# A change to a kernel

A Trainium2 kernel in raw Bass. Each change is traced through the code before it is run; then its result is given, and at the end why.

## The kernel

This version passes the check below. Parts that the changes do not touch are left out, as marked.

~~~python
from contextlib import ExitStack
import concourse.bass as bass
from concourse import mybir
ALU = mybir.AluOpType
ACT = mybir.ActivationFunctionType
F32 = mybir.dt.float32
F32R = mybir.dt.float32r
I8 = mybir.dt.int8
I32 = mybir.dt.int32
AX = mybir.AxisListType
P = 128
SEQ = 256
D = 128
HEADS, DH = 16, 64
PAIRS = HEADS // 2
CH = HEADS * DH
E, DFF = 8, 512
FB = DFF // P
EPS = 1e-5
GT = 512
LOGIT_MIN = -3.5
LEVELS = [16, 8, 4, 2, 1]
MID, S32, S64, S128 = 0, SEQ, SEQ + SEQ // 2, 2 * SEQ
VER = 5 * SEQ // 2
NEG = -3.0e38
def build(nc, x, w_in, w_out, b_in, b_v, cols, alpha, alpha_row, w1, w2, w_router, out):
    T = x.shape[0]
    NT = T // P
    G = T // GT
    TG = GT // P
    NB = GT // SEQ
    outer = ExitStack()
    with outer:
        def sb(name, shape, dt=F32, ctx=outer):
            return ctx.enter_context(nc.sbuf_tensor(name, shape, dt))
        def sem(name, ctx=outer):
            return ctx.enter_context(nc.semaphore(name))
# ... lines 38 to 52 left out
def attention(nc, sb_, sem_, x, w_in, w_out, b_in, b_v, cols, alpha, alpha_row, w1, w2, w_router,
# ... lines 54 to 56 left out
    with ctx:
        def sb(name, shape, dt=F32):
            return sb_(name, shape, dt, ctx)
        def sem(name):
            return sem_(name, ctx)
# ... lines 62 to 65 left out
        STG, CHUNK = 2, 512
# ... lines 67 to 106 left out
        ring = ctx.enter_context(nc.psum_tensor("ring", [P, 2, 512], F32))
        sc = ctx.enter_context(nc.psum_tensor("sc", [P, NB, 2, 512], F32))
        ps_o = ctx.enter_context(nc.psum_tensor("ps_o", [P, 512], F32))
        ps_y = ctx.enter_context(nc.psum_tensor("ps_y", [P, 512], F32))
# ... lines 111 to 161 left out
        FIRST = len(chunks)
# ... lines 163 to 183 left out
        LAST_USES = len(body_uses) + 1
# ... lines 185 to 187 left out
        def use_of(kind, own=True):
            if not own:
                return ahead + start_uses.index(kind)
            return LAST_USES - 1 if kind == ("last_y",) else body_uses.index(kind)
        def full_at(i, g):
            return i // 2 + 1 if g is None else len(start_uses) // 2 + g * (len(body_uses) // 2) + i // 2 + 1
        def read_by(kind, g):
            if kind[0] == "turn_z":
                return xn_raw, g + 1
            if kind[0] == "v":
                return v_ready, 2 * TG * g + kind[1] + 1
            if kind[0] == "turn_y":
                return y_read, 1 + g + 1
            _, p, j = kind
            return (raw_ready, 2 * (PAIRS * g + p) + j + 1) if j < 2 else (gate_ready, PAIRS * g + p + 1)
        block = ctx.enter_context(nc.Block())
        @block.sync
        def _(sp):
            xv = x.rearrange("(t p) d -> p t d", p=P)
            def rows_in(g):
                sp.dma_start(x_all[:, g * TG:(g + 1) * TG, :], xv[:, g * TG:(g + 1) * TG, :])\
                  .then_inc(x0_in if g == 0 else x_loaded, 16)
            rows_in(0)
            small = [(col[:], cols), (bi[:], b_in), (bv[:], b_v.to_broadcast([P, CH])), (al_row, alpha_row),
                     (wr_sb[:], w_router)]
            for n, (src, _, _, c) in enumerate(chunks):
                if n == FIRST:
                    for g in range(1, G):
                        rows_in(g)
                if n in staged and staged.index(n) >= STG:
                    sp.wait_ge(lo_done, staged[staged.index(n) - STG] + 1)
                sp.dma_start(landing[n], src[:, c:c + CHUNK]).then_inc(arrival[n][0], 16)
                if n < len(small):
                    sp.dma_start(*small[n]).then_inc(small_in, 16)
        @block.gpsimd
        def _(pool):
            nc.gpsimd.memset(ident[:], 1.0).then_inc(mask_ready, 1)
            nc.gpsimd.memset(causal, 1.0).then_inc(mask_ready, 1)
            pool.wait_ge(mask_ready, 2)
            nc.gpsimd.affine_select(out=ident[:], in_=ident[:], compare_op=ALU.is_equal, fill=0.0, base=0,
                                    pattern=[[1, P]], channel_multiplier=-1).then_inc(ident_ready, 1)
            for t in (0, 2):
                nc.gpsimd.affine_select(out=causal[:, t, :], in_=causal[:, t, :], compare_op=ALU.is_ge, fill=0.0,
                                        base=0, pattern=[[1, P]], channel_multiplier=-1).then_inc(mask_ready, 1)
            nc.gpsimd.iota(it[:, 0, :], pattern=[[1, P]], base=0, channel_multiplier=0).then_inc(iota_ready, 1)
            nc.gpsimd.iota(it[:, 1, :], pattern=[[0, P]], base=0, channel_multiplier=1).then_inc(iota_ready, 1)
            nc.gpsimd.memset(a_sb[:], 0.0).then_inc(zeros_ready, 1)
            for n, (_, hi, lo, c) in enumerate(chunks):
                h, l = hi[:, c:c + CHUNK], lo[:, c:c + CHUNK]
                if n < FIRST:
                    pool.wait_ge(hi_done, n + 1)
                else:
                    pool.wait_ge(*arrival[n])
                    nc.gpsimd.tensor_copy(h, landing[n]).then_inc(ffn_split, 1)
                    pool.wait_ge(ffn_split, n - FIRST + 1)
                nc.gpsimd.tensor_tensor(l, landing[n], h.bitcast(F32), ALU.subtract).then_inc(lo_done, 1)
        @block.scalar
        def _(act):
            act.dma_start(al[:], alpha).then_inc(al_in, 16)
            def high(n):
                _, hi, _, c = chunks[n]
                act.wait_ge(*arrival[n])
                nc.scalar.activation(hi[:, c:c + CHUNK], landing[n], ACT.Copy).then_inc(hi_done, 1)
            def deviations(g, which):
                act.wait_ge(stats_done, 2 * g + which + 1)
                nc.scalar.activation(std[:], mv[:, :, 1], ACT.Sqrt, bias=eps_col[:, 0:1])\
                  .then_inc(std_done, 1)
            def rows_of(buf, g, t):
                return buf[:, bass.ds(g * TG + t, 1), :].rearrange("p a d -> p (a d)")
            def normalised(dst, src, g, rstd_, shift_):
                act.sem_inc(scale_turn, 1)
                for t in range(TG):
                    last = nc.scalar.activation(dst(t), rows_of(src, g, t), ACT.Identity, bias=shift_[:, t:t + 1],
                                                scale=rstd_[:, t:t + 1])
                return last
            def write_u(g):
                act.wait_ge(scale_ready, 2 * g + 1)
                normalised(lambda t: rows_of(u_all, g, t), x_all, g, rstd, shift).then_inc(u_ready, 1)
            def write_z(g):
                act.wait_ge(scale_ready, 2 * g + 2)
                normalised(lambda t: z[:, t, :], u_all, g, rstd, shift).then_inc(z_ready, 1)
            def filled(i, g):
                act.wait_ge(ring_full[i % 2], full_at(i, g))
                return ring[:, i % 2, :]
            def xn_out(g, i, at):
                src = filled(i, at)
                nc.scalar.activation(xn_hi[:], src, ACT.Identity, bias=col[:, 2:3], scale=col[:, 1:2])
                nc.scalar.activation(xn[:], src, ACT.Identity, bias=col[:, 2:3], scale=col[:, 1:2])\
                  .then_inc(xn_raw, 1)
            def evac_qk(p, g, uses, at):
                for j, dst in enumerate((q_raw, k_raw)):
                    src = filled(uses[j], at)
                    act.wait_ge(ver_ready, 2 * (PAIRS * g + p) + j + 1)
                    nc.scalar.activation(dst[:], src, ACT.Identity, bias=bi[:, j, p:p + 1]).then_inc(raw_ready, 1)
            def evac_gate(p, g, uses, at):
                src = filled(uses[2], at)
                act.wait_ge(og_ready, PAIRS * g + p + 1)
                nc.scalar.activation(gate[:, p % 2, :], src, ACT.Silu, bias=bi[:, 2, p:p + 1])\
                  .then_inc(gate_ready, 1)
            def uses_of(p, own=True):
                return [use_of(("proj", p, j), own) for j in range(3)]
# ... lines 289 to 341 left out
        def _(pe):
            def three(dst, w_hi, w_lo, x_hi, x_lo, start=True, stop=True):
                nc.tensor.matmul(dst, w_hi, x_hi, start=start, stop=False)
                nc.tensor.matmul(dst, w_hi, x_lo, start=False, stop=False)
                return nc.tensor.matmul(dst, w_lo, x_hi, start=False, stop=stop)
            def at(i, before=None):
                if before:
                    pe.wait_ge(*before)
                return ring[:, i % 2, :], ring_full[i % 2]
            def turn(dst, full, src):
                for t in range(TG):
                    mm = nc.tensor.transpose(dst[:, t * P:(t + 1) * P], src[:, t * P:(t + 1) * P], ident[:])
                mm.then_inc(full, 1)
            def value(use, bank):
                dst, full = bank
                h, t = divmod(use, TG)
                rows, c = slice(t * P, (t + 1) * P), slice(h * 512, (h + 1) * 512)
                three(dst, xn_hi[:, rows], xn_lo[:, rows], wi_hi[:, 3, c], wi_lo[:, 3, c]).then_inc(full, 1)
            def proj(p, j, bank):
                dst, full = bank
                c = slice(p * P, (p + 1) * P)
                three(dst, wi_hi[:, j, c], wi_lo[:, j, c], xn_hi[:], xn_lo[:]).then_inc(full, 1)
            z_flat = z[:].rearrange("p t d -> p (t d)")
            def body(g, last, levels):
                R = 1 + len(levels)
                def claim(kind, own=True):
                    i = use_of(kind, own)
                    if i == 0:
                        before = gate_ready, PAIRS * g + 1
                    elif i == 1:
                        before = y_read, g + 1
                    else:
                        before = read_by(body_uses[i - 2], g + 1 if i - 2 >= ahead else g)
                    return at(i, before)
                def diagonal(p, b, r, c0):
                    h = slice(r * DH, (r + 1) * DH)
                    for t in range(2):
                        mm = nc.tensor.matmul(sc[:, b, r, 2 * t * P:2 * t * P + P],
                                              kv[h, p % 2, b, c0 + t * P:c0 + (t + 1) * P],
                                              qv[h, p % 2, b, c0 + t * P:c0 + (t + 1) * P],
                                              start=True, stop=True)
                    return mm
# ... lines 384 to 402 left out
                def finer(p):
                    n = PAIRS * g + p
                    for i, L in enumerate(levels):
                        pe.wait_ge(lv_ready, len(levels) * n + i + 1)
                        for b in range(NB):
                            pe.wait_ge(a_ready, 2 * R * n + 2 * (i + 1) + b + 1)
                            for r in range(2):
                                mm = diagonal(p, b, r, S32)
                            mm.then_inc(sc_done, 1)
# ... lines 412 to 431 left out
                def project_out(p):
                    n = PAIRS * g + p
                    pe.wait_ge(og_ready, 2 + n + 1)
                    three(ps_y[:], wo_hi[:, p, :], wo_lo[:, p, :], og_hi[:], og_lo[:], start=(p == 0),
                          stop=(p == PAIRS - 1)).then_inc(wo_done, 1)
# ... lines 437 to 473 left out
            def groups(levels):
                pe.sem_inc(sc_done, 2 * (1 + len(levels)) + 1)
                with pe.Fori(0, G - 1) as g:
                    body(g, False, levels)
                body(G - 1, True, levels)
            def start_claim(i):
                return at(i, read_by(start_uses[i - 2], 0) if i >= 2 else None)
# ... lines 481 to 487 left out
            for j in range(3):
                pe.wait_ge(lo_done, 2 + j)
                proj(0, j, start_claim(1 + TG + j))
            pe.sem_inc(out_done, 2)
            pe.sem_inc(wo_done, 1)
            pe.wait_ge(narrow_ready, 1)
            small_logit = pe.value_load(narrow[0:1, 0:1], min_val=0, max_val=1)
# ... lines 495 to 499 left out
        def _(dve):
            step = [0]
            def chain(ins):
                step[0] += 1
                ins.then_inc(dve_step, 1)
                dve.wait_ge(dve_step, step[0])
            def rows_of(buf, g, t):
                return buf[:, bass.ds(g * TG + t, 1), :].rearrange("p a d -> p (a d)")
            def moments(src, g, mv_, link):
                dve.sem_inc(norm_turn, 1)
                for t in range(TG):
                    last = nc.vector.bn_stats(stats[:, t, :], rows_of(src, g, t))
                link(last)
                dve.sem_inc(norm_turn, 1)
                for t in range(TG):
                    last = nc.vector.bn_aggr(mv_[:, t, :], stats[:, t, :])
                return last
            def scales(mv_, std_, rstd_, shift_, link):
                link(nc.vector.reciprocal(rstd_[:], std_[:]))
                return nc.vector.scalar_tensor_tensor(out=shift_[:], in0=mv_[:, :, 0], scalar=-1.0, in1=rstd_[:],
                                                      op0=ALU.mult, op1=ALU.mult)
            def rows_a(g, link):
                if link is not chain:
                    dve.wait_ge(z_ready, g)
                moments(x_all, g, mv, link).then_inc(stats_done, 1)
            def rows_b(g, link):
                dve.wait_ge(std_done, 2 * g + 1)
                scales(mv, std, rstd, shift, link).then_inc(scale_ready, 1)
            def rows_c(g, link):
                dve.wait_ge(u_ready, g + 1)
                moments(u_all, g, mv, link).then_inc(stats_done, 1)
            def rows_d(g, link):
                r = bass.ds(g * TG, TG)
                link(nc.vector.tensor_tensor(x_all[:, r, :], x_all[:, r, :], u_all[:, r, :], ALU.add))
                dve.wait_ge(std_done, 2 * g + 2)
                scales(mv, std, rstd, shift, link).then_inc(scale_ready, 1)
            def split_xn(g):
                dve.wait_ge(xn_raw, g + 1)
                nc.vector.tensor_tensor(xn_lo[:], xn[:], xn_hi[:].bitcast(F32), ALU.subtract).then_inc(xn_ready, 1)
            def filled(i, g):
                dve.wait_ge(ring_full[i % 2], full_at(i, g))
                return ring[:, i % 2, :]
            def value_out(use, src):
                h, t = divmod(use, TG)
                c = slice(h * 512, (h + 1) * 512)
                nc.vector.tensor_tensor(v_sb[:, t, c], src, bv[:, c], ALU.add).then_inc(v_ready, 1)
            def doubled(ks):
                for k in ks:
                    a_k = pow_up[:, :, k:k + 1].to_broadcast([P, PAIRS, k])
                    nc.vector.tensor_tensor(pow_up[:, :, k + 1:2 * k + 1], pow_up[:, :, 1:k + 1], a_k, ALU.mult)
                    chain(nc.vector.tensor_tensor(pow_dn[:, :, 128 - 2 * k:128 - k], pow_dn[:, :, 128 - k:128],
                                                  a_k, ALU.mult))
            dve.sem_inc(ver_ready, 2)
            dve.sem_inc(a_ready, 2)
            dve.sem_inc(o_read, 1)
            dve.sem_inc(y_read, 1)
            dve.sem_inc(og_ready, 2)
            nc.vector.memset(eps_col[:], EPS).then_inc(eps_ready, 1)
            nc.vector.memset(pow_up[:, :, 0], 1.0)
# ... lines 559 to 582 left out
            def groups(levels):
                R = 1 + len(levels)
                def decayed(dst, raw, p, odd, tab_mid, tab):
                    def spans(L):
                        return raw[:].rearrange("c (b n o l) -> c b n o l", b=NB, o=2, l=L)[:, :, :, odd, :]
# ... lines 588 to 602 left out
                def up(p, L):
                    return pow_up[:, p:p + 1, 0:L]
                def down(p, L):
                    return pow_dn[:, p:p + 1, P - L:P]
                def versions_q(p, g):
                    n = PAIRS * g + p
                    dve.wait_ge(sc_done, 2 * R * n + 1)
                    dve.wait_ge(raw_ready, 2 * n + 1)
                    decayed(qv, q_raw, p, 1, mid_q, up).then_inc(ver_ready, 1)
                def versions_k(p, g):
                    n = PAIRS * g + p
                    dve.wait_ge(raw_ready, 2 * n + 2)
                    decayed(kv, k_raw, p, 0, mid_k, down).then_inc(ver_ready, 1)
                def versions(p, g):
                    versions_q(p, g)
                    versions_k(p, g)
                def keep(b, i):
                    m = mask[:, i, :, :].rearrange("p t q -> p (t q)").unsqueeze(1)
                    dve.sem_inc(keep_turn, 1)
                    nc.vector.copy_predicated(a_sb[:, b, :, :], m.to_broadcast([P, 2, 3 * P]),
                                              sc[:, b, :, 0:3 * P]).then_inc(a_ready, 1)
                def level(dst, p, tab, L):
                    return nc.vector.tensor_tensor(
                        dst[:, p % 2, :, S32:S32 + SEQ].rearrange("c b (n l) -> c b n l", l=L),
                        dst[:, p % 2, :, MID:MID + SEQ].rearrange("c b (n l) -> c b n l", l=L),
                        tab(p, L).unsqueeze(1).to_broadcast([P, NB, SEQ // L, L]), ALU.mult)
                def masked(p, g):
                    n = PAIRS * g + p
                    for b in range(NB):
                        dve.wait_ge(sc_done, 2 * R + 1 + 2 * R * n + b + 1)
                        dve.wait_ge(out_done, 2 * n + b + 1)
                        keep(b, 0)
                    for i, L in enumerate(levels):
                        level(qv, p, up, L)
                        level(kv, p, down, L).then_inc(lv_ready, 1)
                        for b in range(NB):
                            dve.wait_ge(sc_done, 2 * R + 1 + 2 * R * n + 2 * (i + 1) + b + 1)
                            keep(b, 1 + i)
                def gated(p, g):
                    n = PAIRS * g + p
                    dve.wait_ge(out_done, 2 + 2 * n + 2)
                    dve.wait_ge(gate_ready, n + 1)
                    nc.vector.tensor_tensor(og[:], ps_o[:], gate[:, p % 2, :], ALU.mult).then_inc(o_read, 1)
                    dve.wait_ge(o_read, 1 + n + 1)
                    dve.wait_ge(wo_done, n + 1)
                    nc.vector.tensor_copy(og_hi[:], og[:]).then_inc(og_raw, 1)
                    dve.wait_ge(og_raw, n + 1)
                    nc.vector.tensor_tensor(og_lo[:], og[:], og_hi[:].bitcast(F32), ALU.subtract)\
                      .then_inc(og_ready, 1)
                def first_scores(g):
                    versions_k(0, g)
                    dve.wait_ge(lo_done, FIRST)
                    versions(1, g)
                    value_out(TG, filled(use_of(("v", TG)), g))
                    masked(0, g)
                STEPS = 7
                def body(g, last):
                    done = [0]
                    def link(ins):
                        done[0] += 1
                        ins.then_inc(u_step, 1)
                        dve.wait_ge(u_step, STEPS * g + done[0])
                    for p in range(1, PAIRS):
                        if 2 <= p < PAIRS - 1:
                            versions(p + 1, g)
                        if not last and p in (2, 3, 4, 5):
                            if p == 2:
                                dve.wait_ge(x_loaded, 16 * (G - 1))
                            (rows_a, rows_b, rows_c, rows_d)[p - 2](g + 1, link)
                        masked(p, g)
                        if p < TG:
                            value_out(TG + p, filled(use_of(("v", TG + p)), g))
                        if p == PAIRS - 1 and not last:
                            for t in range(TG):
                                value_out(t, filled(use_of(("v", t), False), g))
                        gated(p, g)
                        if p == PAIRS - 2 and not last:
                            split_xn(g + 1)
                    if not last:
                        versions_q(0, g + 1)
                    src = filled(use_of(("last_y",) if last else ("turn_y",)), g)
                    r = bass.ds(g * TG, TG)
                    nc.vector.tensor_tensor(x_all[:, r, :], src.rearrange("p (t d) -> p t d", t=TG),
                                            x_all[:, r, :], ALU.add).then_inc(y_read, 1)
                    dve.wait_ge(y_read, 1 + g + 1)
                    if not last:
                        first_scores(g + 1)
                    moments(x_all, g, mv3, link).then_inc(stats3_done, 1)
                    if not last:
                        gated(0, g + 1)
                        versions(2, g + 1)
                    dve.wait_ge(std3_done, g + 1)
                    scales(mv3, std3, rstd3, shift3, link).then_inc(scale3_ready, 1)
                    assert done[0] == (2 if last else STEPS), done
                versions_q(0, 0)
                first_scores(0)
                gated(0, 0)
                versions(2, 0)
                with dve.Fori(0, G - 1) as g:
                    body(g, False)
                body(G - 1, True)
            def general_masks():
                nc.vector.tensor_copy(mask[:, 0, :, :], causal)
                nc.vector.memset(mask[:, 1:, 1, :], 0)
                dve.wait_ge(iota_ready, 2)
                apart, test = y_sb[:, 2 * P:3 * P], y_sb[:, 3 * P:4 * P]
                xor = og[:, 3 * P:4 * P].bitcast(I32)
                chain(nc.vector.tensor_tensor(xor, it[:, 0, :], it[:, 1, :], ALU.bitwise_xor))
                chain(nc.vector.tensor_copy(apart, xor))
                for i, L in enumerate(LEVELS):
                    chain(nc.vector.tensor_scalar(test, apart, float(L), None, ALU.is_ge))
                    chain(nc.vector.scalar_tensor_tensor(out=test, in0=apart, scalar=float(2 * L), in1=test,
                                                         op0=ALU.is_lt, op1=ALU.mult))
                    for t in (0, 2):
                        last = nc.vector.tensor_tensor(mask[:, 1 + i, t, :], test, causal[:, t, :], ALU.mult)
                    chain(last)
                chain(nc.vector.tensor_scalar(test, apart, 32.0, None, ALU.is_ge))
                chain(nc.vector.scalar_tensor_tensor(out=test, in0=apart, scalar=0.0, in1=test,
                                                     op0=ALU.is_equal, op1=ALU.add))
                for t in (0, 2):
                    last = nc.vector.tensor_tensor(mask[:, 0, t, :], test, causal[:, t, :], ALU.mult)
                chain(last)
            small_logit = dve.value_load(narrow[0:1, 0:1], min_val=0, max_val=1)
            before_masks = step[0]
            with dve.If(small_logit):
                general_masks()
                groups(LEVELS)
            with dve.Else():
                step[0] = before_masks
                chain(nc.vector.tensor_copy(mask[:, 0, :, :], causal))
                groups([])
def experts(nc, sb_, sem_, out, x_all, u_all, ident, ffn_w, wr_sb, NT, G, TG):
    T = NT * P
    HR = 4
    K = E * FB
    ctx = ExitStack()
    with ctx:
        def sb(name, shape, dt=F32):
            return sb_(name, shape, dt, ctx)
        def sem(name):
            return sem_(name, ctx)
        xt = sb("xt", [P, T])
        xt_hi = sb("xt_hi", [P, T], F32R)
        xt_lo = sb("xt_lo", [P, T], F32R)
        lg = sb("lg", [P, NT, E])
        ex = sb("ex", [P, NT, E])
        cand = sb("cand", [P, NT, E])
        first = sb("first", [P, NT, E])
        second = sb("second", [P, NT, E])
        rest = sb("rest", [P, NT, E])
        red = sb("red", [P, NT])
        rank = sb("rank", [P, E])
        gates = sb("gates", [P, NT, 64], F32R)
        gates_t = sb("gates_t", [64, T], F32R)
        pick_f = sb("pick_f", [64, E, P])
        pick = sb("pick", [64, E, P], F32R)
        h = sb("h", [P, 2, GT])
        h_hi = sb("h_hi", [P, HR, GT], F32R)
        h_lo = sb("h_lo", [P, HR, GT], F32R)
        gb = sb("gb", [P, 2, GT])
        part = sb("part", [P, GT])
        acc = sb("acc", [P, GT])
        ps = ctx.enter_context(nc.psum_tensor("ps", [P, 8, 512], F32))
        Y, GB, TR = 4, 6, 7
        dve_step2 = sem("dve_step2")
        turned = sem("turned")
        xt_ready = sem("xt_ready")
        xt_high_ready = sem("xt_high_ready")
        xt_split = sem("xt_split")
        logits_done = sem("logits_done")
        centred = sem("centred")
        exp_done = sem("exp_done")
        rank_ready = sem("rank_ready")
        pick_ready = sem("pick_ready")
        pick_split = sem("pick_split")
        gates_ready = sem("gates_ready")
        gates_turned = sem("gates_turned")
        gates_t_ready = sem("gates_t_ready")
        h_full = sem("h_full")
        h_act = sem("h_act")
        h_split = sem("h_split")
        y_step = sem("y_step")
        gb_full = sem("gb_full")
        gb_turn = sem("gb_turn")
        gb_ready = sem("gb_ready")
        y_used = sem("y_used")
        acc_step = sem("acc_step")
        acc_turned = sem("acc_turned")
        out_ready = sem("out_ready")
        out_sent = sem("out_sent")
        block = ctx.enter_context(nc.Block())
        @block.sync
        def _(sp):
            ov = out.rearrange("(t p) d -> p t d", p=P)
            for g in range(G):
                sp.wait_ge(out_ready, g + 1)
                sp.dma_start(ov[:, g * TG:(g + 1) * TG, :], x_all[:, g * TG:(g + 1) * TG, :]).then_inc(out_sent, 16)
            sp.wait_ge(out_sent, 16 * G)
        @block.gpsimd
        def _(pool):
            for e in range(E):
                last = nc.gpsimd.memset(rank[:, e:e + 1], float(E - e))
            last.then_inc(rank_ready, 1)
            nc.gpsimd.memset(pick_f[:], 1.0).then_inc(pick_ready, 1)
            pool.wait_ge(pick_ready, 1)
            for k in range(2):
                rows = slice(32 * k, 32 * k + 32)
                nc.gpsimd.affine_select(out=pick_f[rows, :, :], in_=pick_f[rows, :, :], compare_op=ALU.is_equal,
                                        fill=0.0, base=0, pattern=[[-1, E], [0, P]],
                                        channel_multiplier=1).then_inc(pick_ready, 1)
        LAG = 2
        AHEAD_PE, AHEAD = 4, 6
        @block.scalar
        def _(act):
            def xt_high(g):
                nc.scalar.activation(xt_hi[:, g * GT:(g + 1) * GT], ps[:, g, :], ACT.Copy).then_inc(xt_high_ready, 1)
            for g in range(G):
                act.wait_ge(turned, g + 1)
                if g == 0:
                    xt_high(g)
                nc.scalar.activation(xt[:, g * GT:(g + 1) * GT], ps[:, g, :], ACT.Copy).then_inc(xt_ready, 1)
            act.wait_ge(centred, 1)
            nc.scalar.activation(ex[:], lg[:], ACT.Exp).then_inc(exp_done, 1)
            def block_out(k, g):
                n = K * g + k
                k = k % K
                act.wait_ge(h_full, n + 1)
                act.wait_ge(h_split, n + 1)
                nc.scalar.activation(h[:, k % 2, :], ps[:, k % HR, :], ACT.Silu).then_inc(h_act, 1)
                act.wait_ge(y_step, n + 1)
                nc.scalar.activation(h_hi[:, k % HR, :], ps[:, k % HR, :], ACT.Silu).then_inc(h_act, 1)
            def gates_out(m):
                act.wait_ge(gb_full, m + 1)
                act.wait_ge(y_used, m + 1)
            def expert_gates(k, g):
                e = k % K // FB
                gates_out(E * g + k // FB)
                nc.scalar.activation(gb[:, e % 2, :], ps[:, GB, :], ACT.Copy).then_inc(gb_ready, 1)
            for k in range(HR):
                block_out(k, 0)
            for g in range(G):
                act.wait_ge(gates_turned, g + 1)
                nc.scalar.activation(gates_t[:, g * GT:(g + 1) * GT], ps[0:64, (GB, TR)[g % 2], :], ACT.Copy)\
                  .then_inc(gates_t_ready, 1)
            act.sem_inc(gb_ready, 1)
            for k in range(HR, AHEAD):
                block_out(k, 0)
            expert_gates(FB - 1, 0)
            def body(g, last):
                for k in range(AHEAD, K if last else K + AHEAD):
                    block_out(k, g)
                    if k % FB == FB - 1:
                        expert_gates(k, g)
            with act.Fori(0, G - 1) as g:
                body(g, False)
            body(G - 1, True)
        @block.tensor
        def _(pe):
            def three(dst, w_hi, w_lo, x_hi, x_lo, start=True, stop=True):
                nc.tensor.matmul(dst, w_hi, x_hi, start=start, stop=False)
                nc.tensor.matmul(dst, w_hi, x_lo, start=False, stop=False)
                return nc.tensor.matmul(dst, w_lo, x_hi, start=False, stop=stop)
            def cols(g):
                return bass.ds(g * GT, GT)
            def hidden(k, g):
                g = g + k // K
                k = k % K
                e, f = divmod(k, FB)
                three(ps[:, k % HR, :], ffn_w[0][:, e, f, :], ffn_w[1][:, e, f, :], xt_hi[:, cols(g)],
                      xt_lo[:, cols(g)]).then_inc(h_full, 1)
            def spread_gates(k, g):
                g = g + k // K
                e = k % K // FB
                pe.wait_ge(gb_ready, E * g + e + 1)
                pe.sem_inc(gb_turn, 1)
                nc.tensor.matmul(ps[:, GB, :], pick[:, e, :], gates_t[:, cols(g)], start=True, stop=True)\
                  .then_inc(gb_full, 1)
            def back(k, g):
                g = g + k // K
                k = k % K
                e, f = divmod(k, FB)
                if f == 0:
                    pe.wait_ge(y_used, E * g + e + 1)
                pe.wait_ge(h_split, 2 + K * g + k + 1)
                three(ps[:, Y + e % 2, :], ffn_w[2][:, e, f, :], ffn_w[3][:, e, f, :], h_hi[:, k % HR, :],
                      h_lo[:, k % HR, :], start=(f == 0), stop=(f == FB - 1)).then_inc(y_step, 1)
            for g in range(G):
                for t in range(TG):
                    mm = nc.tensor.transpose(ps[:, g, t * P:(t + 1) * P], u_all[:, g * TG + t, :], ident[:])
                mm.then_inc(turned, 1)
            for g in range(G):
                pe.wait_ge(xt_ready, g + 1)
                for t in range(g * TG, (g + 1) * TG):
                    mm = nc.tensor.matmul(ps[:, TR, t * E:(t + 1) * E], xt[:, t * P:(t + 1) * P], wr_sb[:],
                                          start=True, stop=True)
            mm.then_inc(logits_done, 1)
            pe.sem_inc(y_step, HR)
            pe.wait_ge(xt_split, 1)
            for k in range(LAG):
                hidden(k, 0)
            for k in range(LAG):
                hidden(k + LAG, 0)
                back(k, 0)
            pe.wait_ge(gates_ready, 1)
            for g in range(G):
                if g >= 2:
                    pe.wait_ge(gates_t_ready, g - 1)
                for t in range(TG):
                    mm = nc.tensor.transpose(ps[0:64, (GB, TR)[g % 2], t * P:(t + 1) * P],
                                             gates[:, g * TG + t, :].bitcast(F32), ident[:])
                mm.then_inc(gates_turned, 1)
            for k in range(LAG, AHEAD_PE):
                hidden(k + LAG, 0)
                back(k, 0)
            pe.wait_ge(gates_t_ready, G)
            pe.wait_ge(pick_split, 1)
            spread_gates(FB - 1, 0)
            pe.wait_ge(xt_split, G)
            def body(g, last):
                for k in range(AHEAD_PE, K if last else K + AHEAD_PE):
                    if k + LAG < K or not last:
                        hidden(k + LAG, g)
                        if (k + LAG) % FB == FB - 1:
                            spread_gates(k + LAG, g)
                    back(k, g)
                pe.wait_ge(acc_step, E * (g + 1))
                for t in range(TG):
                    mm = nc.tensor.transpose(ps[:, TR, t * P:(t + 1) * P], acc[:, t * P:(t + 1) * P], ident[:])
                mm.then_inc(acc_turned, 1)
            with pe.Fori(0, G - 1) as g:
                body(g, False)
            body(G - 1, True)
        @block.vector
        def _(dve):
            step = [0]
            def chain(ins):
                step[0] += 1
                ins.then_inc(dve_step2, 1)
                dve.wait_ge(dve_step2, step[0])
            dve.wait_ge(rank_ready, 1)
            nc.vector.memset(gates[:].bitcast(F32), 0.0)
            dve.wait_ge(pick_ready, 3)
            nc.vector.tensor_copy(pick[:], pick_f[:]).then_inc(pick_split, 1)
            def split_xt(g):
                cols = slice(g * GT, (g + 1) * GT)
                dve.wait_ge(xt_ready, g + 1)
                if g == 0:
                    dve.wait_ge(xt_high_ready, 1)
                else:
                    chain(nc.vector.tensor_copy(xt_hi[:, cols], xt[:, cols]))
                nc.vector.tensor_tensor(xt_lo[:, cols], xt[:, cols], xt_hi[:, cols].bitcast(F32), ALU.subtract)\
                  .then_inc(xt_split, 1)
            def low(k, g):
                n = K * g + k
                k = k % K
                dve.wait_ge(h_act, 2 * n + 2)
                nc.vector.tensor_tensor(h_lo[:, k % HR, :], h[:, k % 2, :], h_hi[:, k % HR, :].bitcast(F32),
                                        ALU.subtract).then_inc(h_split, 1)
            dve.sem_inc(h_split, 2)
            dve.sem_inc(y_used, 2)
            split_xt(0)
            def wide(a):
                return a[:].unsqueeze(2).to_broadcast([P, NT, E])
            ranks = rank[:].unsqueeze(1).to_broadcast([P, NT, E])
            def largest(src, hot):
                chain(nc.vector.tensor_reduce(red[:], src, AX.X, ALU.max))
                chain(nc.vector.tensor_tensor(cand[:], src, wide(red), ALU.is_equal))
                chain(nc.vector.tensor_tensor(cand[:], cand[:], ranks, ALU.mult))
                chain(nc.vector.tensor_reduce(red[:], cand[:], AX.X, ALU.max))
                chain(nc.vector.tensor_tensor(hot[:], cand[:], wide(red), ALU.is_equal))
            dve.wait_ge(logits_done, 1)
            logits = ps[:, TR, 0:NT * E].rearrange("p (t e) -> p t e", e=E)
            chain(nc.vector.tensor_reduce(red[:], logits, AX.X, ALU.max))
            nc.vector.tensor_tensor(lg[:], logits, wide(red), ALU.subtract).then_inc(centred, 1)
            dve.wait_ge(centred, 1)
            largest(lg[:], first)
            low(0, 0)
            chain(nc.vector.scalar_tensor_tensor(out=rest[:], in0=first[:], scalar=NEG, in1=lg[:], op0=ALU.mult,
                                                 op1=ALU.add))
            largest(rest[:], second)
            low(1, 0)
            chain(nc.vector.tensor_tensor(first[:], first[:], second[:], ALU.add))
            dve.wait_ge(exp_done, 1)
            chain(nc.vector.tensor_tensor(first[:], first[:], ex[:], ALU.mult))
            chain(nc.vector.tensor_reduce(red[:], first[:], AX.X, ALU.add))
            chain(nc.vector.reciprocal(red[:], red[:]))
            chain(nc.vector.tensor_tensor(first[:], first[:], wide(red), ALU.mult))
            chain(nc.vector.tensor_copy(gates[:, :, 0:E], first[:]))
            nc.vector.tensor_tensor(gates[:, :, 32:32 + E], first[:], gates[:, :, 0:E].bitcast(F32),
                                    ALU.subtract).then_inc(gates_ready, 1)
            for k in range(2, HR):
                low(k, 0)
            for g in range(1, G):
                split_xt(g)
            for k in range(HR, AHEAD):
                low(k, 0)
            def gather(g, e):
                m = E * g + e
                dve.wait_ge(y_step, HR + FB * (m + 1))
                dve.wait_ge(gb_ready, 1 + m + 1)
                y = ps[:, Y + e % 2, :]
                if e == 0:
                    nc.vector.tensor_tensor(acc[:], y, gb[:, e % 2, :], ALU.mult).then_inc(y_used, 1)
                    dve.wait_ge(y_used, 2 + m + 1)
                    dve.sem_inc(acc_step, 1)
                else:
                    nc.vector.tensor_tensor(part[:], y, gb[:, e % 2, :], ALU.mult).then_inc(y_used, 1)
                    dve.wait_ge(y_used, 2 + m + 1)
                    nc.vector.tensor_tensor(acc[:], acc[:], part[:], ALU.add).then_inc(acc_step, 1)
                    dve.wait_ge(acc_step, m + 1)
            def body(g, last):
                for k in range(AHEAD, K if last else K + AHEAD):
                    low(k, g)
                    if k % FB == AHEAD % FB:
                        gather(g, (k - AHEAD) // FB)
                if last:
                    gather(g, E - 1)
                dve.wait_ge(acc_turned, g + 1)
                rows = bass.ds(g * TG, TG)
                nc.vector.tensor_tensor(x_all[:, rows, :], ps[:, TR, :].rearrange("p (t d) -> p t d", t=TG),
                                        x_all[:, rows, :], ALU.add).then_inc(out_ready, 1)
            with dve.Fori(0, G - 1) as g:
                body(g, False)
            body(G - 1, True)
def kernel(**inputs):
    import numpy as np
    import concourse.bacc as bacc
    from concourse.bass_utils import run_bass_kernel_spmd
    a = {k.replace("L0_attn_", "").replace("L0_ffn_", ""): np.asarray(v) for k, v in inputs.items()}
    by_channel = lambda v: v.reshape(PAIRS, P).T
    arrays = {
        "x": a["x"].reshape(-1, D),
        "w_in": np.concatenate([a[n].T for n in ("WQ", "WK", "Wg", "WV")], axis=1),
        "w_out": a["WO"].T.reshape(PAIRS, P, D).transpose(1, 0, 2).reshape(P, CH),
        "b_in": np.stack([by_channel(a[n]) for n in ("bQ", "bK", "bg")], axis=1),
        "b_v": a["bV"].reshape(1, CH),
        "cols": np.stack([a["bO"], a["ln_gamma"], a["ln_beta"]], axis=1),
        "alpha": by_channel(a["alpha_logit"].reshape(-1)),
        "alpha_row": a["alpha_logit"].reshape(1, CH),
        "w1": a["W1"].transpose(2, 0, 1).reshape(D, E * DFF),
        "w2": a["W2"].reshape(E, D, FB, P).transpose(3, 0, 2, 1).reshape(P, E * DFF),
        "w_router": a["Wr"].T,
    }
    arrays = {f"in_{k}": np.ascontiguousarray(v) for k, v in arrays.items()}
    nc = bacc.Bacc("TRN2", target_bir_lowering=False, num_devices=1)
    args = [nc.dram_tensor(n, v.shape, mybir.dt.from_np(v.dtype), kind="ExternalInput").ap()
            for n, v in arrays.items()]
    out = nc.dram_tensor("out_0", arrays["in_x"].shape, F32, kind="ExternalOutput").ap()
    build(nc, *args, out)
    r = run_bass_kernel_spmd(nc, [arrays], core_ids=[0])
    return r.results[0]["out_0"].reshape(a["x"].shape)
~~~

## The check

Each version is built for the chip and then run in the instruction-level simulator with its race detector on. The run must end, and the outputs must be finite and agree with the reference within bounds. A version can fail by a data race, a semaphore race, a deadlock, NaN or inf, wrong values, a read of memory that it has not written, or a refusal by the build. The simulator fills memory that was never written with NaN and refuses most reads of bytes that still belong to an earlier tile.

## Change 1, to the kernel above

~~~diff
--- before.py
+++ after.py
@@ -810,7 +810,7 @@
                 nc.gpsimd.affine_select(out=pick_f[rows, :, :], in_=pick_f[rows, :, :], compare_op=ALU.is_equal,
                                         fill=0.0, base=0, pattern=[[-1, E], [0, P]],
                                         channel_multiplier=1).then_inc(pick_ready, 1)
-        LAG = 2
+        LAG = 3
         AHEAD_PE, AHEAD = 4, 6
         @block.scalar
         def _(act):
@@ -890,17 +890,18 @@
                 for t in range(TG):
                     mm = nc.tensor.transpose(ps[:, g, t * P:(t + 1) * P], u_all[:, g * TG + t, :], ident[:])
                 mm.then_inc(turned, 1)
+            pe.sem_inc(y_step, HR)
+            pe.wait_ge(xt_split, 1)
+            for k in range(LAG):
+                hidden(k, 0)
             for g in range(G):
                 pe.wait_ge(xt_ready, g + 1)
                 for t in range(g * TG, (g + 1) * TG):
                     mm = nc.tensor.matmul(ps[:, TR, t * E:(t + 1) * E], xt[:, t * P:(t + 1) * P], wr_sb[:],
                                           start=True, stop=True)
             mm.then_inc(logits_done, 1)
-            pe.sem_inc(y_step, HR)
-            pe.wait_ge(xt_split, 1)
-            for k in range(LAG):
-                hidden(k, 0)
-            for k in range(LAG):
+            EARLY = 2
+            for k in range(EARLY):
                 hidden(k + LAG, 0)
                 back(k, 0)
             pe.wait_ge(gates_ready, 1)
@@ -911,7 +912,7 @@
                     mm = nc.tensor.transpose(ps[0:64, (GB, TR)[g % 2], t * P:(t + 1) * P],
                                              gates[:, g * TG + t, :].bitcast(F32), ident[:])
                 mm.then_inc(gates_turned, 1)
-            for k in range(LAG, AHEAD_PE):
+            for k in range(EARLY, AHEAD_PE):
                 hidden(k + LAG, 0)
                 back(k, 0)
             pe.wait_ge(gates_t_ready, G)
~~~

### Trace

1. The diff, in order.
   - Hunk 1: `LAG` goes from 2 to 3. It sets how far `hidden` runs ahead of `back` over the `HR = 4` ring in PSUM banks 0 to 3, and when `spread_gates` is issued.
   - Hunk 2: `pe.sem_inc(y_step, HR)`, `pe.wait_ge(xt_split, 1)` and the first `hidden` loop (now k = 0, 1, 2) move ahead of the logits loop with its `xt_ready` waits. `EARLY = 2` bounds the next loop.
   - Hunk 3: the loop after the gate transposes starts at `EARLY`, so it still runs k = 2, 3.

2. Does `LAG = 3` still reuse ring banks safely? `hidden(k + 3)` writes bank (k + 3) % 4, last used by `hidden(k - 1)`. Just before it, `back(k - 1)` ran `pe.wait_ge(h_split, 2 + K * g + k + 1)`, which with k - 1 asks for `low(k - 1)`. That `low` waited `h_act >= 2 * n + 2`, after both ACT reads of the bank. For k = 4, `hidden(7)` takes bank 3 after `back(3)` needed h_split 6, meaning lows 0 to 3. For k = 35, `hidden(38)` takes bank 2 after `back(34)`. The ring is safe in steady state.

3. Does the earlier `spread_gates` deadlock? In the body it fires at k = 4, with `hidden(7)`, e = 1, and asks gb_ready 2. ACT gives one by `sem_inc` and one by `expert_gates(FB - 1, 0)`, after `block_out(5, 0)`. That needs h_full 6 and y_step 6. `hidden(5)` is issued at k = 2, and the 4 credits plus backs 0 and 1 give 6. Later, k = 28 asks gb_ready 8, needing expert_gates(6), which follows block_out(27); hidden 27 is out by then, and y_used asks only gather(5). At k = 32 the index 35 becomes e = 0 of the next group. The last group skips k + 3 >= 32. No cycle appears.

4. Do the prologue counts agree? `hidden` covers 0 to 2, then 3 and 4 with backs 0 and 1, then 5 and 6 with backs 2 and 3. The body begins at k = 4 with hidden 7, so none is skipped. DVE runs low(0) and low(1) before `gates_ready`, enough for those two backs. ACT's `block_out(3, 0)` finds hidden(3) issued before the gates wait. This agrees.

5. What does the moved block lose? Formerly, before `hidden(0, 0)`, the PE had run `pe.wait_ge(xt_ready, g + 1)` for every g. Now it has only `pe.wait_ge(xt_split, 1)`. The operands of hidden(0..2) are `xt_hi` and `xt_lo` columns of group 0, and `split_xt(0)` waits `xt_ready >= 1` and `xt_high_ready >= 1` before raising xt_split. The reads are covered.

6. Are the destinations covered? The transposes write `ps[:, g, t * P:(t + 1) * P]`, so group 1's turned data sits in bank 1 and group 2's, if present, in bank 2. ACT reads them by `nc.scalar.activation(xt[:, g * GT:(g + 1) * GT], ps[:, g, :], ACT.Copy).then_inc(xt_ready, 1)`. `three(ps[:, k % HR, :], ...)` for `hidden(1, 0)` writes bank 1 with `start=True`, and `hidden(2, 0)` bank 2.
   On ACT: turned 1, xt_high(0), xt(0) raising xt_ready to 1, turned 2, xt(1) raising it to 2. DVE needs only xt_ready 1 to raise xt_split to 1. So xt_split 1 says that bank 0 was evacuated and says nothing of bank 1. The PE then issues hidden(0) and hidden(1) with no further wait; the wait for xt_ready 2 now comes after them.

7. Could another edge order ACT's read of bank 1? `turned` runs from PE to ACT, the wrong way. `h_full` is raised by the matmuls and waited on by ACT only in `block_out`, later in its stream. The other DVE waits before xt_split, `rank_ready` and `pick_ready`, come from GpSimd. No edge runs from xt(1) to hidden(1). ACT's copy of 512 columns may be running during the write. The Trainium skill's PSUM page says that TensorE writing while ScalarE reads the same bank and quadrant is a collision that hardware does not arbitrate, and that the reader mostly gets wrong data.

8. Does this depend on G? The assignment of T is not printed, but the loops `Fori(0, G - 1)`, the loads for g from 1 to G - 1, and `if g >= 2` are written for several groups. With G at least 2, bank 1 suffices; with G = 4, banks 1 and 2 are both exposed. Bank 3 is not, since `hidden(3, 0)` follows the xt_ready loop.

9. Remaining place: logits in bank 7 now follow the hidden matmuls in banks 0 to 2, so they do not overlap. The gate transposes into banks 6 and 7 still follow `gates_ready`, which follows DVE's logits reads. These hold.

10. Weighing: ring reuse and semaphore counts survive the larger lag. The moved block drops the protection of bank 1 (and 2) against ACT's pending copies, unordered on every schedule. If timing favours ACT the values may still be right, but the detector should report the unordered pair first. The forecast is a PSUM data race between `hidden(1, 0)` and ACT's copy of group 1.

Verdict before the run: it fails with a data race (chance of passing: 4 in 100).

### Result

The version failed with a data race.

~~~text
PsumBankConflict: PSUM bank conflict (core 0): PE WRITE(ps) and the earlier Activation READ(ps) both use PSUM bank 1, partitions 0-31, and nothing orders them: the earlier instruction is Activation instruction #184 and engine PE is only synchronized with Activation instructions through #183.
Prior Instruction I-7004 : ACT Activation wait:S[turned]>=2 out=[dt.float32@xt_set+512:[[2048, 128], [1, 512]]] in=[dt.float32@ps_set+512:[[4096, 128], [1, 512]], 0, 1, 0] func=ActivationFunctionType.Copy  update:S[xt_ready]++1
Current Instruction I-7502 :  PE Matmult out=[dt.float32@ps_set+512:[[4096, 128], [1, 512]]] in=[dt.float32r@xt_hi_set:[[2048, 128], [1, 512]], dt.float32r@w1_hi_set+128:[[4096, 128], [1, 128]]] start_tensor_calc=True stop_tensor_calc=False tile_size=(128, 128) tile_position=(0, 0) 
~~~

## Trying a fix

Step 6 found this. ACT's copy of PSUM bank 1, instruction #184, waits for `turned` 2 and raises `xt_ready` to 2; PE, synchronised only through #183, starts `hidden(1, 0)` there. The moved loop needs `xt_ready` 2 before bank 1 and 3 before bank 2.

~~~diff
--- before.py
+++ after.py
@@ -894,4 +894,5 @@
             pe.wait_ge(xt_split, 1)
             for k in range(LAG):
+                pe.wait_ge(xt_ready, min(k + 1, G))
                 hidden(k, 0)
             for g in range(G):
~~~

Counts 1, 2 and 3 order each early write after ACT's copy of that bank; `xt_split` also covers the extra read of bank 0, and `hidden(3, 0)` still follows all copies. No cycle arises, since those copies need only `turned`, whose transposes PE has already issued. The early matmuls and the larger lag remain. The remaining risk is a race or a count in the `LAG = 3` steady state, which the first fault hid, but the recounted ring and gate waits close. Chance of passing: 91 in 100.

The patched version passed the check.

The pass confirms the ordering in the simulator; the patched version was not run on a chip. The patch cures the fault: `hidden(1, 0)` and `hidden(2, 0)` give up overlap with ACT's copies of their banks, while the early block and `LAG = 3` stay. The wait for count 1 repeats what `xt_split` implies, and `min` changes nothing at G = 4. No run tested the bank 2 wait alone.

## Why change 1 failed

The deciding rule is the one on the Trainium skill's PSUM page: a TensorE write and a ScalarE read of one bank and quadrant must be ordered. Before the change, the loop of `pe.wait_ge(xt_ready, g + 1)` stood ahead of the first `hidden` and protected every bank that it writes. Hardware raises an error instead of arbitrating, and the read mostly comes back wrong, so an overlap on a chip would end in that error and mostly in wrong values; this was not run on a chip.

The trace in hindsight. Step 6 decided it, and the message names the pair that it gives for bank 1.

Step 3 is false in a detail: "y_used asks only gather(5)". `gates_out(6)` waits for `y_used` 7, and the 2 credits leave 5 increments, from e = 0 to 4, so the last one needed is `gather(0, 4)`. The finding of no cycle stands.

Step 8 is false in a detail: the assignment of T is printed, as `T = x.shape[0]` in `build` and `T = NT * P` in `experts`; only the shape of `x` is not given. Step 8 therefore left G open; the row length of 2048 in the message gives G = 4. The patched version keeps `LAG = 3` and the earlier `spread_gates`, which supports steps 2 to 4 in the simulator. Bank 2, the other exposure named, is covered there by `xt_ready` 3.

To carry over. When PSUM writes are moved above a loop of waits, check for each bank written whether the remaining wait proves that the earlier reader of that bank has finished, not merely that the operands of the new write are ready.
